# A change to a kernel

A Trainium2 kernel in raw Bass. Each change is traced through the code before it is run; then its result is given, and at the end why.

## The inputs

The reference program's inputs, by name, type and shape:

~~~text
L0_attn_x: float32 [8, 1024, 256]
L0_attn_Wq: float32 [256, 256]
L0_attn_Wk: float32 [256, 256]
L0_attn_Wv: float32 [256, 256]
L0_attn_Wo: float32 [256, 256]
L0_ffn_q_node_w: float32 [15, 256]
L0_ffn_q_node_b: float32 [15]
L0_ffn_q_w1: float32 [16, 256, 64]
L0_ffn_q_b1: float32 [16, 64]
L0_ffn_q_w2: float32 [16, 64, 256]
L0_ffn_q_b2: float32 [16, 256]
L0_ffn_k_node_w: float32 [15, 256]
L0_ffn_k_node_b: float32 [15]
L0_ffn_k_w1: float32 [16, 256, 64]
L0_ffn_k_b1: float32 [16, 64]
L0_ffn_k_w2: float32 [16, 64, 256]
L0_ffn_k_b2: float32 [16, 256]
L0_ffn_v_node_w: float32 [15, 256]
L0_ffn_v_node_b: float32 [15]
L0_ffn_v_w1: float32 [16, 256, 64]
L0_ffn_v_b1: float32 [16, 64]
L0_ffn_v_w2: float32 [16, 64, 256]
L0_ffn_v_b2: float32 [16, 256]
~~~

## The kernel

This version passes the check below. Parts that the changes do not touch are left out, as marked.

~~~python
from contextlib import ExitStack
import concourse.bass as bass
from concourse import mybir
from concourse.alu_op_type import AluOpType as ALU
ACT = mybir.ActivationFunctionType
F32 = mybir.dt.float32
F32R = mybir.dt.float32r
BF16 = mybir.dt.bfloat16
P = 128
LN_EPS = 1e-5
B, S, C = 8, 1024, 256
HEADS, DH = 16, 16
WIN = 64
# ... lines 14 to 16 left out
GH = 8
DV = DH + 1
XPAD = HALO + S + (P - HALO)
VT = XPAD // P
KPAD = HALO + S + HALO
STEPS = GH * QT
SPLIT_ROWS = 6 * DH
ROWS = SPLIT_ROWS + 3
NETS = 3
LEAVES, LEAF_W = 16, 64
NODES = LEAVES - 1
NODE_PAD = 16
NCOL = NETS * LEAVES
TILE = 256
N_TILES = (B * S + LEAVES * (TILE - 1)) // TILE
TAB = 48
OUT_ROWS = N_TILES * TILE
CLEAR = 8 * P
CLEARS = 12
# ... lines 36 to 42 stand in the diff
    0: ["V0", "V1", "V2", "R3", "V3", "V4", "S0", "q0", "q1", "k0", "k1", "d0", "T0", "T1", "K0", "X0", "X1"],
    1: ["O0", "O1", "O2", "O3", "X2", "X3", "R0", "q0", "q1", "k0", "k1", "d0", "T0", "T1", "R1", "R2"],
}
START = {
    0: [0, 4, 8, 12, 16, 20, 24, 28, 32, 36, 40, 44, 45, 49, 53, 57, 61],
    1: [0, 4, 8, 12, 16, 20, 24, 28, 32, 36, 40, 44, 45, 49, 53, 61],
}
MAX_AT = (18, 34, 50, 66)
PROJ = "qkd"
WIN_LAGS = (29, 31)
EXP_LAGS, EXP2_LAG = (30, 32), 33
BASE_LAG = 34
PV_LAGS = (34, 35, 36, 37)
TOTAL_LAG, PAIR_LAG = 38, 39
VALUES_AT = (24, 45)
SUM_COPY_AT = 61
OUTSIDE = -30000.0
# ... lines 60 to 66 stand in the diff
    u = 2 * b + g
    return {
        "T": 1 <= u <= 2 * B,
        "q": 0 <= u + 1 < 2 * B, "k": 0 <= u + 1 < 2 * B, "d": 0 <= u + 1 < 2 * B,
        "X": b + 1 < B,
        "V": 0 <= b < B, "S": 0 <= b < B,
        "O": 1 <= b <= B,
        "R": 1 <= b <= B if g == 1 else 2 <= b <= B + 1,
        "K": 2 <= b <= B + 1,
    }[name[0]]
def before(kinds, b, g, j):
    n = 0
    for bb in range(-1, B + 2):
        for gg in (0, 1):
            for jj, name in enumerate(JOBS[gg]):
                if (bb, gg, jj) >= (b, g, j):
                    return n
                if name[0] in kinds and present(name, bb, gg):
                    n += 1
    return n
ALL_JOBS = "TqkXVSORK"
SPLIT_JOBS = "TqkXR"
def wait(eng, sem, value):
    if isinstance(value, int) and value <= 0:
        return
    eng.wait_ge(sem, value)
def alone(eng):
    eng.nop(nofuse=True)
def reuse(s, banks):
    return banks if s >= banks else next(n for n in range(1, STEPS + 1) if (s - n) % STEPS % banks == s % banks)
def wait_alone(eng, sem, value):
    if not isinstance(value, int) or value > 0:
        eng.wait_ge(sem, value)
        alone(eng)
class Shared:
    def __init__(self, nc, ctx):
        def sb(name, shape, dt=F32):
            return ctx.enter_context(nc.sbuf_tensor(name, shape, dt))
        self.xs = [nc.dram_tensor(f"sorted_x{n}", (IN_ROWS, C), F32).ap() for n in range(NETS)]
        self.ident = sb("ident", [P, P])
        self.neg_half = sb("neg_half", [P, QT])
        self.slot = sb("slot", [P, B, QT * NETS], mybir.dt.int32)
# ... lines 109 to 111 left out
    def scatter(self, pool, b, n, t, done):
        where = self.slot[:, b, NETS * t + n:NETS * t + n + 1]
        pool.indirect_dma_start(self.xs[n][:, :], bass.IndirectOffsetOnAxis(ap=where, axis=0),
                                self.y[:, b % 2, t, :], None, bounds_check=IN_ROWS - 1).then_inc(done, 16)
def window_attention(nc, x, w_q, w_k, w_v, w_o, nets, x1, keep):
    with ExitStack() as ctx:
        def sb(name, shape, dt=F32):
            return ctx.enter_context(nc.sbuf_tensor(name, shape, dt))
        def psum(name, shape):
            return ctx.enter_context(nc.psum_tensor(name, shape, F32))
        def sem(name):
            return ctx.enter_context(nc.semaphore(name))
        ident, neg_half, y = keep.ident, keep.neg_half, keep.y
        slot, tile_leaf, xs = keep.slot, keep.tile_leaf, keep.xs
# ... lines 126 to 144 left out
        row_max = [sb(f"row_max{g}", [P, STEPS]) for g in (0, 1)]
# ... lines 146 to 164 left out
        level1 = sb("level1", [P, QT * NETS, 2], BF16)
        level2 = sb("level2", [P, QT * NETS, 4], BF16)
        level3 = sb("level3", [P, QT * NETS, 8], BF16)
        row = rest[:, 0:QT * NCOL].rearrange("p (t l) -> p t l", l=LEAVES)
        sel = sb("sel", [P, (QT + 1) * NETS, LEAVES], BF16)
        slot_f = sb("slot_f", [P, QT * NETS])
        slot_more = sb("slot_more", [P, QT * NETS])
        state = sb("state", [P, 7, NCOL])
        count, cap, room, base, into, owner = (state[:, i] for i in range(6))
        used = state[:, 6, 0:NETS]
        got = sb("got", [P, NCOL])
        over = sb("over", [P, NCOL])
        pages = sb("pages", [P, NETS, LEAVES])
        upto = [sb(f"upto{i}", [P, NETS, LEAVES]) for i in (0, 1)]
        first = sb("first", [P, NETS, LEAVES])
        fresh = sb("fresh", [P, NCOL])
# ... lines 181 to 186 stand in the diff
        zeros = sb("zeros", [P, 2 * C])
        beyond = go[:].rearrange("p t k -> p (t k)")
        earlier = sb("earlier", [P, P], BF16)
        all_ones = sb("all_ones", [P, P], BF16)
        stats = sb("stats", [P, QT, 6])
        mean_var = sb("mean_var", [P, QT, 2])
        var_eps = sb("var_eps", [P, QT])
        rstd = sb("rstd", [P, QT])
        p_diff = [psum(f"p_diff{i}", [P, 512]) for i in range(2)]
        p_half = [psum(f"p_half{i}", [P, 512]) for i in range(3)]
        p_win = psum("p_win", [P, 512])
        p_pv = psum("p_pv", [P, 512])
        p_max = p_win[0:2 * QT, 384:512]
        p_node = p_win[:, 0:2 * NETS * NODE_PAD]
        p_raw = p_half[0][:, 0:2 * NETS * NODE_PAD]
        p_job = psum("p_job", [P, 512])
# ... lines 203 to 210 left out
        s_jdone = sem("job_results_out_of_the_bank")
# ... lines 212 to 229 left out
        s_win0 = sem("window_scores_first_half")
        s_win = sem("window_scores")
        s_e1 = sem("first_exp")
        s_ww = sem("window_weights")
        s_pv = sem("pv_done")
        s_tot = sem("totals")
        s_inv = sem("inverse")
        s_att = sem("attention_pair")
        s_vsum1 = sem("v_sum_copied")
        s_vwin = [sem(f"v_win_loaded{g}") for g in (0, 1)]
        s_stats = sem("stats_ready")
        s_mv = sem("mean_var_ready")
        s_veps = sem("var_eps_ready")
        s_rstd = sem("rstd_ready")
        s_nz = sem("routing_constants")
        s_leaf_id = sem("leaf_numbers")
# ... lines 246 to 251 stand in the diff
        s_nt = sem("nodes_transposed")
        s_nhi = sem("nodes_hi")
        s_nlo = sem("nodes_lo")
        s_rn = sem("node_scores")
        s_go = sem("decisions")
        s_tree = sem("tree_step")
        s_pick = sem("pick_step")
        s_slot = sem("slots")
        s_scat = [sem(f"x1_scattered{i}") for i in (0, 1)]
        s_norm = sem("x1_ready")
        s_store = sem("x1_stored")
        block = ctx.enter_context(nc.Block())
        def x_tiles(t, b):
            return t[bass.ds(b, 1), :, :].rearrange("o (t p) c -> p (o t) c", p=P)
        def batches(unit):
            for b in range(-1, B + 1):
# ... lines 268 to 271 left out
        def jobs(b, g, step, lag):
            if step - lag in START[g]:
                j = START[g].index(step - lag)
                name = JOBS[g][j]
                if present(name, b, g):
                    yield j, name[0], int(name[1:])
        def maxima(b, g, step, lag):
            for age in (1, 0):
                w = 2 * b + g - age
                for i in range(4):
                    if 0 <= w < 2 * B and MAX_AT[i] + lag == step + STEPS * age:
                        yield w, i, 4 * w + i
        def heads_before(t):
            return min(max((t - WIN_LAGS[1] + QT - 1) // QT, 0), 2 * B * GH)
        def maxima_before(t):
            return min(max((t - MAX_AT[0] + 2 * QT - 1) // (2 * QT), 0), 8 * B)
        def nodes(b, g, step, lag):
            for age in (1, 0):
                w = 2 * b + g - age
                for i in range(4):
                    if w % 2 and 1 <= w // 2 <= B and NODES_AT[i] + lag == step + STEPS * age:
                        yield w // 2 - 1, i, 4 * (w // 2 - 1) + i
        def nodes_start(r, i):
            return STEPS * (2 * r + 3) + NODES_AT[i]
        def nodes_before(t):
# ... lines 297 to 307 stand in the diff
                if k >= 0 and k % SCATTER_EVERY == 0 and k // SCATTER_EVERY < NETS * QT:
                    yield r, k // SCATTER_EVERY // QT, k // SCATTER_EVERY % QT
        def late(b, g, step, lag):
            for age in (1, 0):
                w = 2 * b + g - age
                for h in range(GH):
                    if 0 <= w < 2 * B and QT * h + lag == step + STEPS * age:
                        yield w, w % 2, h
        @block.sync
        def _(sp):
            for i, w in enumerate((w_q, w_k, w_v, w_o)):
                sp.dma_start(w_raw[:, i], w.rearrange("(a p) n -> p a n", p=P)).then_inc(s_w, 16)
            def unit(b, g):
                u = 2 * b + g
                if g == 0 and b == -1:
                    sp.dma_start(x_in[:], x_tiles(x, 0)).then_inc(s_x, 16)
# ... lines 324 to 338 left out
            def load_x(b):
                wait_alone(sp, s_jmm, before(ALL_JOBS, b, 0, 0))
# ... lines 341 to 346 left out
            def clear(n, k):
                wait_alone(sp, s_nz, 6)
                rows = xs[n][CLEAR * k:CLEAR * k + CLEAR, :].rearrange("(p i j) c -> p i (j c)", p=P, j=2)
                sp.dma_start(rows, zeros[:].unsqueeze(1).to_broadcast([P, CLEAR // P // 2, 2 * C])).then_inc(s_clear, 16)
# ... lines 351 to 355 left out
            def load_stack(b, g, h):
# ... lines 357 to 361 left out
                wait_alone(sp, s_diff, STEPS * u + QT * (h + 1))
                rows = slice(DH * h, DH * h + DH)
                half = SPLIT_ROWS // 2
                for parts, stack, cols in ((q_parts, q_stack, slice(0, S)),
# ... lines 366 to 369 left out
                    else:
                        sources = parts[rows, 0:1, :].to_broadcast([DH, 3, parts.shape[2]]), parts[rows, 1:4, :]
# ... lines 372 to 379 left out
        def _(pool):
# ... lines 381 to 388 left out
            const(nc.gpsimd.affine_select(out=ident[:], in_=ident[:], compare_op=ALU.not_equal, fill=1.0,
                                          base=0, pattern=[[-1, P]], channel_multiplier=1))
            const(nc.gpsimd.affine_select(out=outside[:], in_=outside[:], compare_op=ALU.is_ge, fill=OUTSIDE,
                                          base=0, pattern=[[-1, WIN]], channel_multiplier=1))
            pool.wait_ge(s_const, 4)
            const(nc.gpsimd.affine_select(out=outside[:], in_=outside[:], compare_op=ALU.is_ge, fill=OUTSIDE,
                                          base=WIN - 1, pattern=[[1, WIN]], channel_multiplier=-1))
# ... lines 396 to 424 left out
            nc.gpsimd.affine_select(out=earlier[:], in_=earlier[:], compare_op=ALU.is_ge, fill=0.0,
                                    base=-1, pattern=[[1, P]], channel_multiplier=-1).then_inc(s_nz, 1)
            nc.gpsimd.memset(zeros[:], 0.0).then_inc(s_nz, 1)
            def table(i):
                if i < LEAVES:
                    nc.gpsimd.memset(leaf_id[:, :, i:i + 1], float(i)).then_inc(s_leaf_id, 1)
            def unit(b, g):
                u = 2 * b + g
                for s in range(STEPS):
                    if b == 0:
                        table(STEPS * g + s)
# ... lines 436 to 443 left out
                    for j, kind, i in jobs(b, g, s, 3):
                        if kind in PROJ:
                            k = before(PROJ, b, g, j)
                            parts = {"q": q_parts, "k": k_parts, "d": d_parts}[kind]
                            low = 3 if kind == "q" else 1
                            cols = slice(512 * i, 512 * i + 512)
                            if kind == "d":
                                pool.wait_ge(s_drest, before("d", b, g, j) + 1)
                            else:
                                pool.wait_ge(s_jdone, before(ALL_JOBS, b, g, j) + 1)
                            alone(pool)
                            nc.gpsimd.tensor_copy(parts[:, 2, cols], rest[:]).then_inc(s_mid, 1)
                            pool.wait_ge(s_mid, k + 1)
                            nc.gpsimd.tensor_tensor(parts[:, low, cols], rest[:], parts[:, 2, cols],
                                                    ALU.subtract).then_inc(s_parts, 1)
                            copy, of = (0, 1) if kind == "q" else (3, 2)
                            nc.gpsimd.tensor_copy(parts[:, copy, cols], parts[:, of, cols]).then_inc(s_twice, 1)
                    for w, o, h in late(b, g, s, PAIR_LAG):
                        if h % 2:
                            pair(b, g, w, h // 2)
                    for r, n, t in scatters(b, g, s):
# ... lines 465 to 475 stand in the diff
                alone(pool)
                nc.gpsimd.tensor_copy(m_parts[:, 1, :], m_rest[:]).then_inc(s_mmid, 1)
                pool.wait_ge(s_mmid, k + 1)
                nc.gpsimd.tensor_tensor(m_parts[:, 2, :], m_rest[:], m_parts[:, 1, :],
                                        ALU.subtract).then_inc(s_mparts, 1)
                pool.wait_ge(s_mparts, k + 1)
                wait(pool, s_win, GH * (w - 1) + 2 * i + 2)
                alone(pool)
                for part in range(3):
                    row = SPLIT_ROWS + part
                    pool.dma_start(q_stack[row:row + 1, 2 * i:2 * i + 2, :],
                                   m_parts[:, part, :]).then_inc(s_mrow, 16)
            def values(b, g):
                pool.wait_ge(s_jdone, before(ALL_JOBS, b, 0, JOBS[0].index("V4")) + 1)
                wait(pool, s_pv, GH * (2 * b + g - 1))
                alone(pool)
# ... lines 492 to 495 left out
            def pair(b, g, w, p):
                k = 4 * w + p
                pool.wait_ge(s_inv, k + 1)
                if p == 0:
                    wait(pool, s_jdone, before(ALL_JOBS, w // 2, w % 2, JOBS[w % 2].index("T1") + 1))
                t = total[:, p % 2].rearrange("p (a q) d -> p a q d", a=2)
                r = inv[:, p % 2].rearrange("p (a q) -> p a q", a=2).unsqueeze(3).to_broadcast([P, 2, QT, DH])
                dst = att[:, :, 32 * p:32 * p + 32].rearrange("p q (a d) -> p a q d", a=2)
                for a in (0, 1):
                    ins = nc.gpsimd.tensor_tensor(dst[:, a], t[:, a, :, 0:DH], r[:, a], ALU.mult)
                ins.then_inc(s_att, 1)
            def spread(b):
                pool.wait_ge(s_mv, QT * (b + 1))
                alone(pool)
                nc.gpsimd.tensor_scalar(var_eps[:], mean_var[:, :, 1], LN_EPS, None, ALU.add).then_inc(s_veps, 1)
# ... lines 511 to 516 left out
        def _(pe):
            pe.wait_ge(s_const, 3)
            def three(out, l_hi, l_lo, r_hi, r_lo, first, last):
                for n, (l, r) in enumerate(((l_hi, r_hi), (l_lo, r_hi), (l_hi, r_lo))):
                    ins = nc.tensor.matmul(out, l, r, start=first and n == 0, stop=last and n == 2)
                return ins
            def job(b, g, j, kind, i, part):
                u = 2 * b + g
                if part == 0:
                    wait(pe, s_jdone, before(ALL_JOBS, b, g, j))
                    if JOBS[g][j - 1] == "k1":
                        wait(pe, s_kdiff, before("k", b, g, j) // 2)
# ... lines 529 to 543 left out
                if kind == "K":
                    blocks = sel[:].rearrange("p (t n) l -> p t (n l)", n=NETS)
                    ranks = p_job[:, 0:(QT + 1) * NCOL].rearrange("p (t k) -> p t k", k=NCOL)
                    if part == 0:
                        nc.tensor.matmul(ranks, earlier[:], blocks, start=True, stop=False, skip_group_check=True)
                    for t in range(4 * part, 4 * part + 4):
                        ins = nc.tensor.matmul(ranks[:, t + 1:QT + 1], all_ones[:],
                                               blocks[:, t:t + 1].to_broadcast([P, QT - t, NCOL]),
# ... lines 552 to 557 left out
                if kind in "qk":
                    w, c = PROJ.index(kind), part
# ... lines 560 to 569 left out
                if kind == "S":
                    for t in range(VT // 3 * part, VT // 3 * part + VT // 3):
                        ins = nc.tensor.matmul(p_job[:, 0:C].rearrange("p (h d) -> p h d", d=DH),
                                               ones[:].to_broadcast([P, P]),
# ... lines 574 to 582 left out
            def unit(b, g):
# ... lines 584 to 597 left out
                for s in range(STEPS):
                    if cur:
                        if s == 0:
                            scores(u, g, 0, s_diff)
                        if s + 1 < STEPS:
# ... lines 603 to 605 left out
                        if s + 1 < STEPS:
# ... lines 607 to 623 left out
            def node_scores(r, i, k):
                pe.wait_ge(s_jdone, before(ALL_JOBS, *route_job(r, i)) + 1)
# ... lines 626 to 633 left out
            def max_transpose(w, i, k):
                pe.wait_ge(s_max, STEPS * w + 2 * QT * (i + 1))
                wait(pe, s_e1, 2 * heads_before(2 * QT * k + MAX_AT[0]))
                alone(pe)
                nc.tensor.transpose(p_max, row_max[w % 2][:, 2 * QT * i:2 * QT * i + 2 * QT],
                                    ident[:]).then_inc(s_mt, 1)
            def scores(u, g, s, which):
                h, q = s // QT, s % QT
                k = STEPS * u + s
# ... lines 643 to 654 left out
            def window_scores(w, o, h, half):
# ... lines 656 to 662 left out
                nc.tensor.matmul(p_win[:].rearrange("p (i j) -> p i j", j=WIN), ident_b[:],
                                 outside[:].unsqueeze(1).to_broadcast([P, NBLK // 2, WIN]),
                                 start=True, stop=False, skip_group_check=True)
                edge = slice((512 - WIN) * half, (512 - WIN) * half + WIN)
                nc.tensor.matmul(p_win[:, edge], ident_b[:], pads[:, half:half + 1].to_broadcast([P, WIN]),
# ... lines 668 to 677 left out
            def minus_blocks(w, o, h):
# ... lines 679 to 681 left out
                nc.tensor.matmul(p_pv[:, 0:2 * QT * DV].rearrange("p (i d) -> p i d", d=DV),
                                 neg_one[:].to_broadcast([P, P]), v_win[o][:, :, h, :], start=True, stop=False,
# ... lines 684 to 703 left out
        def _(act):
# ... lines 705 to 707 left out
            def job(b, g, j, kind, i):
                u = 2 * b + g
                if kind == "d":
                    act.wait_ge(s_kdiff, before("d", b, g, j) + 1)
                    nc.scalar.activation(d_parts[:, 0, :], k_diff, ACT.Copy).then_inc(s_dhi, 1)
                    return
                act.wait_ge(s_jmm, before(ALL_JOBS, b, g, j) + 1)
# ... lines 715 to 732 left out
                if kind == "V":
# ... lines 734 to 737 left out
                    nc.scalar.activation(
                        v_tiles[:, 2 * i:2 * i + n, :, 0:DH],
                        p_job[:, 0:C * n].rearrange("p (t h d) -> p t h d", d=DH, h=HEADS),
                        ACT.Copy).then_inc(s_jdone, 1)
            def unit(b, g):
# ... lines 743 to 747 left out
                for s in range(STEPS):
                    if cur:
                        k = STEPS * u + s
# ... lines 751 to 776 left out
        def _(dve):
# ... lines 778 to 781 left out
            nc.vector.memset(v_sum[0][:, :, DH:DV], float(S))
            nc.vector.memset(sel[:, QT * NETS:, :], 0.0).then_inc(s_tree, 1)
            nc.vector.memset(state[:], 0.0).then_inc(s_state, 1)
            for w in range(4):
                dve.wait_ge(s_whi, w + 1)
                nc.vector.tensor_tensor(w_lo[:, w], w_raw[:, w], w_hi[:, w].bitcast(F32),
                                        ALU.subtract).then_inc(s_wlo, 1)
            def job(b, g, j, kind, i):
                u = 2 * b + g
                if kind == "d":
                    dve.wait_ge(s_dhi, before("d", b, g, j) + 1)
                    dve.wait_ge(s_parts, before(PROJ, b, g, j))
                    nc.vector.tensor_tensor(rest[:], k_diff, d_parts[:, 0, :], ALU.subtract).then_inc(s_drest, 1)
                elif kind in SPLIT_JOBS:
                    dve.wait_ge(s_jact, before(SPLIT_JOBS, b, g, j) + 1)
                else:
                    dve.wait_ge(s_jmm, before(ALL_JOBS, b, g, j) + 1)
                if kind == "T":
                    nc.vector.tensor_tensor(at_lo[:, 1 - g, 512 * i:512 * i + 512], p_job[:],
                                            at_hi[:, 1 - g, 512 * i:512 * i + 512].bitcast(F32),
                                            ALU.subtract).then_inc(s_jdone, 1)
                if kind == "R":
                    nc.vector.tensor_tensor(rt_lo[:], p_job[:].rearrange("p (c n) -> p c n", c=2),
                                            rt_hi[:].bitcast(F32), ALU.subtract).then_inc(s_jdone, 1)
                if kind == "K":
# ... lines 807 to 812 stand in the diff
                                            room.unsqueeze(1).to_broadcast([P, QT, NCOL]), ALU.is_ge).then_inc(s_pick, 1)
                    nc.vector.tensor_tensor(row.rearrange("p (t n) l -> p t (n l)", n=NETS), ranks,
                                            into.unsqueeze(1).to_broadcast([P, QT, NCOL]), ALU.add).then_inc(s_jdone, 1)
                if kind == "X":
                    at = HALO + 512 * (i % 2)
                    nc.vector.tensor_tensor(xt_lo[:, i // 2, at:at + 512], p_job[:],
                                            xt_hi[:, i // 2, at:at + 512].bitcast(F32),
                                            ALU.subtract).then_inc(s_jdone, 1)
                if kind in "qk":
                    if kind == "k" and i == 0:
                        dve.wait_ge(s_kfirst, before("d", b, g, j) + 1)
                    wait(dve, s_parts, before(PROJ, b, g, j))
                    parts = {"q": q_parts, "k": k_parts}[kind]
                    nc.vector.tensor_tensor(rest[:], p_job[:], parts[:, int(kind == "q"), 512 * i:512 * i + 512],
                                            ALU.subtract).then_inc(s_jdone, 1)
                    if kind == "k" and i == 1:
                        nc.vector.tensor_tensor(k_diff, k_diff, p_job[:], ALU.subtract).then_inc(s_kdiff, 1)
                if kind == "S":
                    wait(dve, s_vsum1, b)
                    nc.vector.tensor_copy(v_sum[0][:, :, 0:DH],
                                          p_job[:, 0:C].rearrange("p (h d) -> p h d", d=DH)).then_inc(s_jdone, 1)
                if kind == "O":
                    if i == 0:
                        dve.wait_ge(s_xres, 16 * b)
                    nc.vector.tensor_tensor(y[:, (b - 1) % 2, 2 * i:2 * i + 2].rearrange("p t c -> p (t c)"), p_job[:],
                                            y[:, (b - 1) % 2, 2 * i:2 * i + 2].rearrange("p t c -> p (t c)"),
                                            ALU.add).then_inc(s_jdone, 1)
            def number_pages():
                dve.wait_ge(s_nz, 5)
                nc.vector.tensor_reduce(page_no[:], earlier[:], mybir.AxisListType.X, ALU.add).then_inc(s_state, 1)
                dve.wait_ge(s_state, 2)
                nc.vector.tensor_scalar(page_no[:], page_no[:], -1.0, float(P - 1),
                                        ALU.mult, ALU.add).then_inc(s_state, 1)
            def nodes_low():
                dve.wait_ge(s_small, 16 * 2 * NETS)
                nc.vector.tensor_scalar(node_b[:], node_b[:], -1.0, None, ALU.mult)
                dve.wait_ge(s_nhi, 1)
                nc.vector.tensor_tensor(node_lo[:].rearrange("p c n -> p (c n)"), p_raw,
                                        node_hi[:].rearrange("p c n -> p (c n)").bitcast(F32),
                                        ALU.subtract).then_inc(s_nlo, 1)
# ... lines 853 to 859 stand in the diff
                    node_b[:].rearrange("p n k -> p (n k)").unsqueeze(1).to_broadcast([P, 2, NETS * NODE_PAD]),
                    ALU.is_ge).then_inc(s_go, 1)
            def tree(r, k):
                first = 1 + TREE * r
                if k == 0:
                    dve.wait_ge(s_go, 4 * (r + 1))
                    nc.vector.tensor_copy(level1[:, :, 1:2], go[:, :, 0:1]).then_inc(s_tree, 1)
                    nc.vector.tensor_scalar(level1[:, :, 0:1], go[:, :, 0:1], -1.0, 1.0,
                                            ALU.mult, ALU.add).then_inc(s_tree, 1)
                    return
                parent, nodes_of, child = ((level1[:], slice(1, 3), level2[:]), (level2[:], slice(3, 7), level3[:]),
                                           (level3[:], slice(7, 15), sel[:, 0:QT * NETS, :]))[(k - 1) // 2]
                dve.wait_ge(s_tree, first + 1 + k)
                if k % 2:
                    nc.vector.tensor_tensor(child[:, :, 1::2], parent, go[:, :, nodes_of], ALU.mult).then_inc(s_tree, 1)
                else:
# ... lines 876 to 962 stand in the diff
            def row_mean_var(b, q):
                dve.wait_ge(s_stats, QT * (b - 1) + q + 1)
                alone(dve)
                nc.vector.bn_aggr(mean_var[:, q], stats[:, q]).then_inc(s_mv, 1)
            def normalise(b, q):
                dve.wait_ge(s_rstd, b + 1)
                nc.vector.tensor_scalar(y[:, b % 2, q], y[:, b % 2, q], mean_var[:, q, 0:1], rstd[:, q:q + 1],
                                        ALU.subtract, ALU.mult).then_inc(s_norm, 1)
            def unit(b, g):
                cur = 0 <= b < B
                u = 2 * b + g
                if u == 0:
                    nodes_low()
                    number_pages()
                for s in range(STEPS):
                    h, q = s // QT, s % QT
                    if cur:
                        k = STEPS * u + s
                        dve.wait_ge(s_above, k + 1)
                        dve.wait_ge(s_half, k + 1)
                        alone(dve)
                        nc.vector.tensor_tensor_reduce(
                            out=above[:, s % 4], in0=p_half[s % 3][:], in1=above[:, s % 4], scale=1.0, scalar=-3.0e38,
                            op0=ALU.add, op1=ALU.max, accum_out=row_max[g][:, s:s + 1]).then_inc(s_max, 1)
                    if g == 1 and 1 <= b <= B and NORM_FIRST <= s < NORM_FIRST + QT:
                        normalise(b - 1, s - NORM_FIRST)
                    for w, i, k in maxima(b, g, s, 1):
                        dve.wait_ge(s_mhi, k + 1)
                        wait(dve, s_mparts, k)
                        nc.vector.scalar_tensor_tensor(m_rest[:], p_max, -1.0, m_parts[:, 0, :],
                                                       ALU.mult, ALU.subtract).then_inc(s_mrest, 1)
# ... lines 994 to 1009 left out
                    if g == 0 and 2 <= b <= B + 1 and TREE_AT <= s < TREE_AT + TREE - 1:
                        tree(b - 2, s - TREE_AT)
# ... lines 1012 to 1021 left out
            def totals(b, w, o, h):
# ... lines 1023 to 1026 left out
                if h == 0 and o == 0:
                    dve.wait_ge(s_jdone, before(ALL_JOBS, w // 2, 0, JOBS[0].index("S0")) + 1)
# ... lines 1029 to 1031 left out
                for n in (0, 1):
                    rows = slice(64 * n, 64 * n + 64)
                    ins = nc.vector.tensor_tensor(total[rows, h // 2 % 2, QT * (h % 2):QT * (h % 2) + QT, :],
                                                  bank[rows, :, n, :],
                                                  v_sum[o][rows, h, :].unsqueeze(1).to_broadcast([64, QT, DV]),
                                                  ALU.add)
                ins.then_inc(s_tot, 1)
            batches(unit)
            dve.wait_ge(s_place, PLACE * B)
            nc.vector.tensor_reduce(page_leaf[:], owner.rearrange("p (n l) -> p n l", n=NETS),
                                    mybir.AxisListType.X, ALU.add).then_inc(s_owned, 1)
# ... lines 1043 to 1056 left out
def leaf_attention(nc, x1, nets, out, keep):
    with ExitStack() as ctx:
        def sb(name, shape, dt=F32):
            return ctx.enter_context(nc.sbuf_tensor(name, shape, dt))
        def psum(name, shape):
            return ctx.enter_context(nc.psum_tensor(name, shape, F32))
        def sem(name):
            return ctx.enter_context(nc.semaphore(name))
# ... lines 1065 to 1074 left out
        w1 = [at(f"w1_{i}", arena + SLOT * i, [P, LEAVES, 5, LEAF_W], F32R) for i in (0, 1)]
        w2 = [at(f"w2_{i}", arena + SLOT * i + 20480, [P, 2, LEAVES, C], F32R) for i in (0, 1)]
        b2 = [at(f"b2_{i}", arena + SLOT * i + 53248, [P, LEAVES * C]) for i in (0, 1)]
# ... lines 1078 to 1091 left out
        tile_leaf, place = keep.tile_leaf, keep.slot
        ones_r = sb("ones_r", [P, TILE], F32R)
        b1_hi = sb("b1_hi", [P, 4, LEAF_W], F32R)
        xt2_hi = at("tile_t_hi", batch_arena + 16384, [P, 2, 2, TILE], F32R)
        xt2_lo = at("tile_t_lo", batch_arena + 20480, [P, 2, 2, TILE], F32R)
        w1s = at("w1_tile", batch_arena + 24576, [P, 2, 5, LEAF_W], F32R)
        hid = at("hid", batch_arena + 29696, [P, 2, TILE], F32R)
# ... lines 1099 to 1112 left out
        p_hid = [p_pair[0][:, 512 * i:512 * i + TILE] for i in (0, 1)]
# ... lines 1114 to 1162 left out
        def loaded(eng, table, first, count, top_value):
            _, values = nc.values_load_multi_w_load_instructions(
                table[0:1, first:first + count], [eng], min_val=0, max_val=top_value,
                skip_runtime_bounds_check_because="the tables are clamped to these bounds where they are made")
            return values
        def leaf_of(eng, values, n, i):
            if i % GROUP == 0:
                values[n] = loaded(eng, tile_leaf[:, n], i, GROUP, LEAVES - 1)
# ... lines 1171 to 1177 left out
        def weight_transfer(eng, n, k):
# ... lines 1179 to 1182 left out
            elif k < 4:
                r = 32 * (k - 2)
                dst, src = w1[s][r:r + 1, :, 4, :].bitcast(F32), c1.unsqueeze(0)
# ... lines 1186 to 1216 left out
        def value_halves(g):
            b, k = g // QT, g % QT
            at = (5, 7) if b == 0 else (3, 5)
            return [at.index(k)] if b + 1 < B and k in at else []
        def job_part(b, r):
            net, i = r // 4, r % 4
            return net, 2 * i, slice(TILE * i, TILE * i + TILE)
        @block.sync
        def _(sp):
# ... lines 1226 to 1228 left out
            for j in range(LAST):
                if j < LAST:
# ... lines 1231 to 1234 left out
                    sp.dma_start(xr[:, j % X_TILES], xs[n][TILE * i:TILE * i + TILE, :]
# ... lines 1236 to 1251 left out
        def _(pool):
# ... lines 1253 to 1274 left out
            for g in range(STEPS2):
# ... lines 1276 to 1283 left out
                alone(pool)
                nc.gpsimd.tensor_scalar(var_eps[:, g % 2:g % 2 + 1], mean_var[:, g % 2, 1:2], LN_EPS, None,
                                        ALU.add).then_inc(s_veps, 1)
# ... lines 1287 to 1290 left out
        def _(pe):
            def three(out_, l_hi, l_lo, r_hi, r_lo, first, last):
                for n, (l, r) in enumerate(((l_hi, r_hi), (l_lo, r_hi), (l_hi, r_lo))):
                    ins = nc.tensor.matmul(out_, l, r, start=first and n == 0, stop=last and n == 2)
                return ins
            leaves = {}
            def tile_transposes(j):
                pe.wait_ge(s_xl[j % X_TILES], 16 * (j // X_TILES + 1))
                wait(pe, s_flo, j - 1)
                for c in (0, 1):
                    for t in (0, 1):
                        ins = nc.tensor.transpose(p_one[j % 2][:, TILE * c + P * t:TILE * c + P * t + P],
# ... lines 1303 to 1330 left out
            def qk_transposes(b, r):
# ... lines 1332 to 1336 left out
                for c in (0, 1):
                    for t in (0, 1):
                        ins = nc.tensor.transpose(p_qk[:, TILE * c + P * t:TILE * c + P * t + P],
# ... lines 1340 to 1398 left out
        def _(act):
# ... lines 1400 to 1422 left out
            def stage(j):
# ... lines 1424 to 1426 left out
                flat = w1[n % 2][:].rearrange("p l k h -> p (l k h)").bitcast(F32)
                src = flat[:, bass.ds(leaf * (5 * LEAF_W), 5 * LEAF_W)]
# ... lines 1429 to 1449 left out
            def store(j):
                n, i = ITEMS[j]
                act.wait_ge(s_ev, j + 1)
                act.dma_start(ys[n][TILE * i:TILE * i + TILE, :].rearrange("(p j) c -> p j c", p=P),
# ... lines 1454 to 1501 left out
        def _(dve):
            dve.wait_ge(s_set, SETUP)
            nc.vector.memset(ones_r[:].bitcast(F32), 1.0).then_inc(s_ones, 1)
            def piece(n, k):
                dve.wait_ge(s_whi[n], k + 1)
                hi, lo = weight_piece(n, k)
                nc.vector.tensor_tensor(lo, lo.bitcast(F32), hi.bitcast(F32), ALU.subtract).then_inc(s_wlo[n], 1)
                if k < 4:
                    ls = slice(4 * k, 4 * k + 4)
                    dve.wait_ge(s_bhi[n], 2 * k + 2)
                    nc.vector.tensor_tensor(w1[n % 2][32:33, ls, 4, :], w1[n % 2][32:33, ls, 4, :].bitcast(F32),
                                            b1_hi[32:33].bitcast(F32), ALU.subtract).then_inc(s_blo[n], 1)
# ... lines 1514 to 1516 left out
            def tile_lo(j):
                dve.wait_ge(s_fhi, j + 1)
                nc.vector.tensor_tensor(xt2_lo[:, j % 2].rearrange("p c n -> p (c n)"), p_one[j % 2][:],
                                        xt2_hi[:, j % 2].rearrange("p c n -> p (c n)").bitcast(F32),
                                        ALU.subtract).then_inc(s_flo, 1)
            def hidden(j):
                dve.wait_ge(s_hhi, j + 1)
                rows = slice(0, LEAF_W)
                nc.vector.scalar_tensor_tensor(hid[LEAF_W:P, j % 2], p_hid[j % 2][rows], 0.0,
                                               hid[rows, j % 2].bitcast(F32), ALU.max,
                                               ALU.subtract).then_inc(s_hlo, 1)
            def evacuate(j):
# ... lines 1529 to 1534 left out
                nc.vector.tensor_tensor(yo[:, j % 3], p_y[j % 2].rearrange("p (t c) -> p t c", t=2),
                                        b2[n % 2][:, bass.ds(leaf * C, C)].unsqueeze(1).to_broadcast([P, 2, C]),
                                        ALU.add).then_inc(s_ev, 1)
            def qk_part(b, r):
                net, _, cols = job_part(b, r)
                dve.wait_ge(s_qhi, QK_JOBS * b + r + 1)
                nc.vector.tensor_tensor(qk_lo[b % 2][:, net, :, cols], p_qk[:].rearrange("p (c n) -> p c n", c=2),
                                        qk_hi[b % 2][:, net, :, cols].bitcast(F32), ALU.subtract).then_inc(s_qlo, 1)
            def val_part(b, half):
                dve.wait_ge(s_vhi, 2 * b + half + 1)
                ts = slice(4 * half, 4 * half + 4)
                nc.vector.tensor_tensor(val_lo[b % 2][:, ts], raw[b % 2][:, 2, ts], val_hi[b % 2][:, ts].bitcast(F32),
                                        ALU.subtract).then_inc(s_vlo, 1)
# ... lines 1548 to 1560 left out
            def normalise(g):
                dve.wait_ge(s_rstd, g + 1)
                nc.vector.tensor_scalar(y[:, g % 4], y[:, g % 4], mean_var[:, g % 2, 0:1], rstd[:, g % 2:g % 2 + 1],
                                        ALU.subtract, ALU.mult).then_inc(s_norm, 1)
            for g in range(STEPS2 + 3):
# ... lines 1566 to 1569 left out
                if g < STEPS2:
# ... lines 1571 to 1574 left out
                    nc.vector.tensor_scalar(neg_top[:, g % 2:g % 2 + 1], top[:, g % 2:g % 2 + 1],
                                            -(C ** -0.5), None, ALU.mult).then_inc(s_ntop, 1)
                if 1 <= g <= STEPS2:
                    for j in (0, 1):
# ... lines 1579 to 1581 left out
                        nc.vector.tensor_tensor(lo, p_one[j][:], hi.bitcast(F32), ALU.subtract).then_inc(s_plo, 1)
# ... lines 1583 to 1589 left out
                if 2 <= g < STEPS2 + 2:
# ... lines 1591 to 1594 left out
                    nc.vector.scalar_tensor_tensor(y[:, q % 4], p_out[:, 0:C], inv_mass[:, q % 2:q % 2 + 1],
                                                   y[:, q % 4], ALU.mult, ALU.add).then_inc(s_y, 1)
# ... lines 1597 to 1599 left out
                    alone(dve)
# ... lines 1601 to 1623 left out
~~~

## The check

Each version is built for the chip and then run in the instruction-level simulator with its race detector on. The run must end, and the outputs must be finite and agree with the reference within bounds. A version can fail by a data race, a semaphore race, a deadlock, NaN or inf, wrong values, a read of memory that it has not written, or a refusal by the build. The simulator fills memory that was never written with NaN and refuses most reads of bytes that still belong to an earlier tile.

## Change 1, to the kernel above

~~~diff
--- before.py
+++ after.py
@@ -36,7 +36,8 @@
 IN_ROWS = CLEARS * CLEAR
 TREE = 8
 PICK = 2
-PLACE = 35
+PLACE = 10
+PAGE = 30
 SETUP = 3
 PIECES = 6
 JOBS = {
@@ -60,7 +61,8 @@
 STATS_LAGS = 3, 4, 5
 SPREAD_AT, NORM_FIRST = 18, 20
 NODES_AT = (42, 58, 74, 90)
-TREE_AT, PLACE_AT, SCATTER_AT, SCATTER_EVERY = 27, 56, 82, 4
+TREE_AT, PLACE_AT, SCATTER_AT, SCATTER_EVERY = 27, 56, 74, 4
+PLACE_STEPS = [0, 1, 2, 13, 14, 15, 17, 65, 66, 67]
 STACK_INC = 16 * 6
 CONSTANTS = 19
 def present(name, b, g):
@@ -181,6 +183,7 @@
         more = sb("more", [P, NCOL])
         step_a = sb("step_a", [P, NCOL])
         step_b = sb("step_b", [P, NCOL])
+        step_c = sb("step_c", [P, NCOL])
         leaf_id = sb("leaf_id", [P, NETS, LEAVES])
         page_no = sb("page_no", [P, 1])
         page_leaf = sb("page_leaf", [P, NETS])
@@ -246,6 +249,7 @@
         s_clear = sem("pages_cleared")
         s_state = sem("state_cleared")
         s_place = sem("place_step")
+        s_page = sem("page_step")
         s_owned = sem("page_leaf_ready")
         s_lt = sem("page_leaf_transposed")
         s_small = sem("nodes_loaded")
@@ -297,11 +301,18 @@
             return len([r for r in range(B) for i in range(4) if nodes_start(r, i) < t])
         def route_job(r, i):
             return (r + 1, 1, JOBS[1].index(f"R{i}")) if i < 3 else (r + 2, 0, JOBS[0].index("R3"))
+        def paging(b, g, step):
+            for r in range(B):
+                now = STEPS * (2 * b + g - 2 * (r + 2)) + step - PLACE_AT
+                for k in range(PAGE):
+                    if k // 2 == now:
+                        yield r, k
         def placing(b, g, step):
             for r in range(B):
-                k = STEPS * (2 * b + g - 2 * (r + 2)) + step - PLACE_AT
-                if 0 <= k < PLACE:
-                    yield r, k
+                now = STEPS * (2 * b + g - 2 * (r + 2)) + step - PLACE_AT
+                for k in range(PLACE):
+                    if PLACE_STEPS[k] == now:
+                        yield r, k
         def scatters(b, g, step):
             for r in range(B - 1):
                 k = STEPS * (2 * b + g - 2 * (r + 2)) + step - SCATTER_AT
@@ -465,11 +476,68 @@
                         pool.wait_ge(s_slot, r + 1)
                         pool.wait_ge(s_clear, 16 * NETS * CLEARS)
                         keep.scatter(pool, r, n, t, s_scat[r % 2])
+                    for r, k in paging(b, g, s):
+                        new_pages(r, k)
                     if s == SUM_COPY_AT and g == 0 and 0 <= b < B:
                         pool.wait_ge(s_jdone, before(ALL_JOBS, b, 0, JOBS[0].index("S0")) + 1)
                         wait(pool, s_tot, 2 * GH * b)
                         alone(pool)
                         nc.gpsimd.tensor_copy(v_sum[1][:], v_sum[0][:, GH:HEADS, :]).then_inc(s_vsum1, 1)
+            def new_pages(r, k):
+                pages_, first_ = (t[:].rearrange("p n l -> p (n l)") for t in (pages, first))
+                if k == 0:
+                    pool.wait_ge(s_state, 1)
+                    pool.wait_ge(s_jdone, before(ALL_JOBS, r + 2, 0, JOBS[0].index("K0")) + 1)
+                    wait(pool, s_place, PLACE * r)
+                else:
+                    pool.wait_ge(s_page, PAGE * r + k)
+                alone(pool)
+                if k == 0:
+                    nc.gpsimd.tensor_tensor(over[:], got[:], room, ALU.subtract).then_inc(s_page, 1)
+                if k == 1:
+                    nc.gpsimd.tensor_scalar(pages_, over[:], 0.0, None, ALU.is_gt).then_inc(s_page, 1)
+                if k in (2, 4, 6):
+                    nc.gpsimd.tensor_scalar(step_a[:], over[:], float(TILE * k // 2), None, ALU.is_gt).then_inc(s_page, 1)
+                if k in (3, 5, 7):
+                    nc.gpsimd.tensor_tensor(pages_, pages_, step_a[:], ALU.add).then_inc(s_page, 1)
+                if 8 <= k < 16:
+                    by = 1 << (k - 8) // 2
+                    of = pages if k < 10 else upto[(k - 10) // 2 % 2]
+                    to = upto[(k - 8) // 2 % 2]
+                    if k % 2 == 0:
+                        nc.gpsimd.tensor_copy(to[:, :, 0:by], of[:, :, 0:by]).then_inc(s_page, 1)
+                    else:
+                        nc.gpsimd.tensor_tensor(to[:, :, by:], of[:, :, by:], of[:, :, 0:LEAVES - by],
+                                                ALU.add).then_inc(s_page, 1)
+                if k == 16:
+                    nc.gpsimd.tensor_tensor(first[:], upto[1][:], pages[:], ALU.subtract).then_inc(s_page, 1)
+                if k == 17:
+                    nc.gpsimd.tensor_tensor(first[:], first[:], used.unsqueeze(2).to_broadcast([P, NETS, LEAVES]),
+                                            ALU.add).then_inc(s_page, 1)
+                if k == 18:
+                    nc.gpsimd.tensor_tensor(used, used, upto[1][:, :, LEAVES - 1], ALU.add).then_inc(s_page, 1)
+                if k == 19:
+                    nc.gpsimd.tensor_scalar(fresh[:], first_, float(TILE), None, ALU.mult).then_inc(s_page, 1)
+                if k == 20:
+                    nc.gpsimd.tensor_tensor(fresh[:], fresh[:], cap, ALU.subtract).then_inc(s_page, 1)
+                if k == 21:
+                    nc.gpsimd.tensor_tensor(more[:], fresh[:], base, ALU.subtract).then_inc(s_page, 1)
+                if k == 22:
+                    nc.gpsimd.tensor_scalar(step_a[:], pages_, 0.0, None, ALU.is_gt).then_inc(s_page, 1)
+                if k == 23:
+                    nc.gpsimd.tensor_tensor(step_a[:], step_a[:], more[:], ALU.mult).then_inc(s_page, 1)
+                if k == 24:
+                    nc.gpsimd.tensor_tensor(base, base, step_a[:], ALU.add).then_inc(s_page, 1)
+                if k == 25:
+                    nc.gpsimd.tensor_scalar(step_a[:], pages_, float(TILE), None, ALU.mult).then_inc(s_page, 1)
+                if k == 26:
+                    nc.gpsimd.tensor_tensor(cap, cap, step_a[:], ALU.add).then_inc(s_page, 1)
+                if k == 27:
+                    nc.gpsimd.tensor_tensor(count, count, got[:], ALU.add).then_inc(s_page, 1)
+                if k == 28:
+                    nc.gpsimd.tensor_tensor(room, cap, count, ALU.subtract).then_inc(s_page, 1)
+                if k == 29:
+                    nc.gpsimd.tensor_tensor(into, count, base, ALU.add).then_inc(s_page, 1)
             def max_rows(w, i, k):
                 pool.wait_ge(s_mrest, k + 1)
                 wait(pool, s_mrow, 48 * k)
@@ -807,6 +875,7 @@
                     r = b - 2
                     wait(dve, s_parts, before(PROJ, b, g, j))
                     wait(dve, s_place, PLACE * r)
+                    wait(dve, s_page, PAGE * r)
                     ranks = p_job[:, 0:QT * NCOL].rearrange("p (t k) -> p t k", k=NCOL)
                     nc.vector.tensor_copy(got[:], p_job[:, QT * NCOL:(QT + 1) * NCOL]).then_inc(s_pick, 1)
                     nc.vector.tensor_tensor(beyond.rearrange("p (t k) -> p t k", k=NCOL), ranks,
@@ -853,7 +922,7 @@
             def decide(r, i, k):
                 dve.wait_ge(s_rn, k + 1)
                 dve.wait_ge(s_tree, 1 + TREE * r)
-                wait(dve, s_place, PLACE * r)
+                wait(dve, s_place, PLACE * (r - 1) + 4)
                 nc.vector.tensor_tensor(
                     go[:, 2 * NETS * i:2 * NETS * i + 2 * NETS].rearrange("p (t n) k -> p t (n k)", n=NETS),
                     p_node.rearrange("p (t k) -> p t k", t=2),
@@ -876,87 +945,44 @@
                     nc.vector.tensor_tensor(child[:, :, 0::2], parent, child[:, :, 1::2],
                                             ALU.subtract).then_inc(s_tree, 1)
             def place(r, k):
-                flat = [t[:].rearrange("p n l -> p (n l)") for t in (pages, first)]
+                pages_, first_ = (t[:].rearrange("p n l -> p (n l)") for t in (pages, first))
                 chosen = sel[:, 0:QT * NETS, :]
                 if k == 0:
                     dve.wait_ge(s_pick, PICK * (r + 1))
-                    dve.wait_ge(s_state, 3)
-                    dve.wait_ge(s_leaf_id, LEAVES)
                     dve.wait_ge(s_jdone, before(ALL_JOBS, r + 2, 0, JOBS[0].index("K0")) + 1)
-                else:
-                    dve.wait_ge(s_place, PLACE * r + k)
-                if k == 0:
-                    nc.vector.tensor_tensor(over[:], got[:], room, ALU.subtract).then_inc(s_place, 1)
+                    nc.vector.tensor_tensor(row, row, chosen, ALU.mult).then_inc(s_place, 1)
+                    return
+                dve.wait_ge(s_place, PLACE * r + k)
                 if k == 1:
-                    nc.vector.tensor_scalar(flat[0], over[:], 0.0, None, ALU.is_gt).then_inc(s_place, 1)
-                if 2 <= k < 5:
-                    nc.vector.scalar_tensor_tensor(flat[0], over[:], float(TILE * (k - 1)), flat[0],
-                                                   ALU.is_gt, ALU.add).then_inc(s_place, 1)
-                if 5 <= k < 13:
-                    by = 1 << (k - 5) // 2
-                    of = pages if k < 7 else upto[(k - 7) // 2 % 2]
-                    to = upto[(k - 5) // 2 % 2]
-                    if k % 2:
-                        nc.vector.tensor_copy(to[:, :, 0:by], of[:, :, 0:by]).then_inc(s_place, 1)
-                    else:
-                        nc.vector.tensor_tensor(to[:, :, by:], of[:, :, by:], of[:, :, 0:LEAVES - by],
-                                                ALU.add).then_inc(s_place, 1)
-                if k == 13:
-                    nc.vector.tensor_tensor(first[:], upto[1][:], pages[:], ALU.subtract).then_inc(s_place, 1)
-                if k == 14:
-                    nc.vector.tensor_tensor(first[:], first[:], used.unsqueeze(2).to_broadcast([P, NETS, LEAVES]),
-                                            ALU.add).then_inc(s_place, 1)
-                if k == 15:
-                    nc.vector.tensor_tensor(used, used, upto[1][:, :, LEAVES - 1], ALU.add).then_inc(s_place, 1)
-                if k == 16:
-                    nc.vector.scalar_tensor_tensor(fresh[:], flat[1], float(TILE), cap,
-                                                   ALU.mult, ALU.subtract).then_inc(s_place, 1)
-                if k == 17:
-                    nc.vector.tensor_tensor(more[:], fresh[:], base, ALU.subtract).then_inc(s_place, 1)
-                if k == 18:
-                    nc.vector.tensor_tensor(row, row, chosen, ALU.mult).then_inc(s_place, 1)
-                if k == 19:
                     nc.vector.tensor_reduce(slot_f[:], row, mybir.AxisListType.X, ALU.add).then_inc(s_place, 1)
-                if k == 20:
+                if k == 2:
                     nc.vector.tensor_tensor(beyond, beyond, chosen.rearrange("p t l -> p (t l)"),
                                             ALU.mult).then_inc(s_place, 1)
-                if k == 21:
+                if k == 3:
+                    dve.wait_ge(s_page, PAGE * r + 22)
                     nc.vector.tensor_tensor(row.rearrange("p (t n) l -> p t (n l)", n=NETS),
                                             beyond.rearrange("p (t k) -> p t k", k=NCOL),
                                             more[:].unsqueeze(1).to_broadcast([P, QT, NCOL]), ALU.mult).then_inc(s_place, 1)
-                if k == 22:
+                if k == 4:
                     nc.vector.tensor_reduce(slot_more[:], row, mybir.AxisListType.X, ALU.add).then_inc(s_place, 1)
-                if k == 23:
+                if k == 5:
                     nc.vector.tensor_tensor(slot_f[:], slot_f[:], slot_more[:], ALU.add).then_inc(s_place, 1)
-                if k == 24:
-                    nc.vector.tensor_scalar(step_a[:], flat[0], 0.0, None, ALU.is_gt).then_inc(s_place, 1)
-                if k == 25:
-                    nc.vector.scalar_tensor_tensor(cap, flat[0], float(TILE), cap,
-                                                   ALU.mult, ALU.add).then_inc(s_place, 1)
-                if k == 26:
-                    nc.vector.tensor_tensor(count, count, got[:], ALU.add).then_inc(s_place, 1)
-                if k == 27:
-                    nc.vector.tensor_tensor(room, cap, count, ALU.subtract).then_inc(s_place, 1)
-                if k == 28:
-                    nc.vector.tensor_tensor(step_a[:], step_a[:], more[:], ALU.mult).then_inc(s_place, 1)
-                if k == 29:
-                    nc.vector.tensor_tensor(base, base, step_a[:], ALU.add).then_inc(s_place, 1)
-                if k == 30:
-                    nc.vector.tensor_tensor(into, count, base, ALU.add).then_inc(s_place, 1)
-                if k == 31:
-                    nc.vector.scalar_tensor_tensor(step_b[:], flat[1], page_no[:, 0:1], flat[0],
+                if k == 6:
+                    nc.vector.tensor_copy(slot[:, r, :], slot_f[:]).then_inc(s_slot, 1)
+                    dve.wait_ge(s_page, PAGE * (r + 1))
+                    dve.wait_ge(s_state, 3)
+                    dve.wait_ge(s_leaf_id, LEAVES)
+                    nc.vector.scalar_tensor_tensor(step_b[:], first_, page_no[:, 0:1], pages_,
                                                    ALU.subtract, ALU.add).then_inc(s_place, 1)
-                if k == 32:
-                    nc.vector.scalar_tensor_tensor(step_a[:], flat[1], page_no[:, 0:1],
+                if k == 7:
+                    nc.vector.scalar_tensor_tensor(step_c[:], first_, page_no[:, 0:1],
                                                    leaf_id[:].rearrange("p n l -> p (n l)"),
                                                    ALU.is_le, ALU.mult).then_inc(s_place, 1)
-                if k == 33:
-                    nc.vector.scalar_tensor_tensor(step_a[:], step_b[:], 0.0, step_a[:],
+                if k == 8:
+                    nc.vector.scalar_tensor_tensor(step_c[:], step_b[:], 0.0, step_c[:],
                                                    ALU.is_gt, ALU.mult).then_inc(s_place, 1)
-                if k == 34:
-                    nc.vector.tensor_tensor(owner, owner, step_a[:], ALU.add).then_inc(s_place, 1)
-                if k == 24:
-                    nc.vector.tensor_copy(slot[:, r, :], slot_f[:]).then_inc(s_slot, 1)
+                if k == 9:
+                    nc.vector.tensor_tensor(owner, owner, step_c[:], ALU.add).then_inc(s_place, 1)
             def row_stats(b, g, j, q):
                 dve.wait_ge(s_jdone, before(ALL_JOBS, b, g, j) + 1)
                 nc.vector.bn_stats(stats[:, q], y[:, (b - 1) % 2, q]).then_inc(s_stats, 1)
~~~

### Trace

1. Hunks in order.
   - Constants: `PLACE` goes from 35 to 10, and `PAGE = 30` is new.
   - `SCATTER_AT` goes from 82 to 74, and `PLACE_STEPS` gives the ten offsets.
   - New SBUF tile `step_c` [P, 48] and new semaphore `s_page`.
   - New generator `paging`; `placing` is rewritten.
   - Pool gains `new_pages`, 30 instructions on `got`, `over`, `pages`, `upto`, `first`, `fresh`, `more`, `step_a` and slices of `state`.
   - The K job on Vector gains a wait on `s_page`.
   - The wait in `decide` becomes `PLACE * (r - 1) + 4`.
   - `place` shrinks to ten steps on `row`, `beyond`, `slot_f`, `slot_more`, `slot`, `step_b`, `step_c` and `owner`.

2. Generators. `STEPS` = 8*8 = 64. For r = 0 the origin is step 56 of unit (2,0). `paging` gives k = 0,1 at offset 0, k = 2,3 at offset 1, and k = 28,29 at offset 14, which is step 6 of (2,1). `placing` gives k = 0 at step 56, k = 3 at offset 13 (step 5 of g = 1), k = 6 at offset 17 (step 9), and k = 9 at offset 67 (step 59). For r = 7 the unit is (9,1), which the old offsets up to 34 also reached, and the printed `for s in range(STEPS)` covers step 59. Ten indices and ten offsets agree, so `s_place` reaches `PLACE * B` = 80.

3. Arithmetic of the moved chain.
   - Thresholds: `float(TILE * k // 2)` for k = 2, 4, 6 is 256, 512, 768, equal to the old `TILE * (k - 1)` for 2, 3, 4.
   - Scan: k = 8,9 use by = 1, pages into upto[0]; 10,11 use by = 2, upto[0] into upto[1]; 12,13 use by = 4, upto[1] into upto[0]; 14,15 use by = 8, upto[0] into upto[1].
   - `first` reads upto[1], the last one written.
   - `fresh` = first*256 - cap is taken at 19 and 20, before cap grows at 26; `more` is taken at 21, before base grows at 24. `room` and `into` come after their inputs.
   The values match the old chain.

4. Order inside Pool. Each k > 0 has `pool.wait_ge(s_page, PAGE * r + k)`, so k waits for all earlier increments: k = 1 at r = 1 needs 31, which is 30 plus k = 0. Consecutive Pool instructions are therefore separated by a completion wait. Only Pool increments `s_page` and only Vector increments `s_place`; all uses are monotone.

5. Is `got` ready for Pool at k = 0? Pool waits only on `s_jdone` for K0, which is attached to the third Vector instruction, while `got` comes from the first with `s_pick`. The Trainium skill's PSUM page describes Vector's queue as strict FIFO with updates fired at completion of the carrying instruction. `totals` likewise puts one increment on the last of two Vector writes. `room` and `into` have been read by those same earlier instructions, so Pool's writes at 28 and 29 come later. `wait_ge(s_state, 1)` covers the memset of `state`.

6. Can the next K job overwrite `got` or read old `room`? It waits `s_page` at `PAGE * r`: 0 for r = 0 (skipped), 30 for r = 1, 210 for r = 7. Those are all of the previous batch's steps. Closed.

7. Can Pool overwrite what Vector still reads? `place` reads `more` at k = 3, `first_` at k = 6 and 7, and `pages_` at k = 6. Pool's k = 0 for r+1 waits `s_place` at `PLACE * (r + 1)`, after k = 9. In the other direction, k = 3 waits `PAGE * r + 22`, which is after k = 21 wrote `more`; k = 6 waits `PAGE * (r + 1)`. `step_a` is now Pool's alone and `step_c` Vector's alone; k = 7 writes `step_c` before k = 8 reads it. `owner` is slice 5 of `state`, bytes which Pool never touches.

8. Removed waits in `place`. `s_state` 3 and `s_leaf_id` moved to k = 6, just before the first use of `page_no`; `leaf_id` is first used at k = 7. Those at k = 0 were not needed for `row` and `chosen`. `s_pick` and `s_jdone` remain there. k = 2 reads `beyond` after `s_pick` reached 2*(r+1).

9. `decide` overwrites `go`, which is `beyond`. Old: all of batch r-1. New: `PLACE * (r - 1) + 4`, which means k = 0 to 3 complete. The last reader of `beyond` is k = 3; `place` reads `sel` at k = 0 and 2. r = 0 gives -6 and is skipped; r = 1 gives 4; r = 7 gives 64. `tree` rewrites `sel` only after `s_go`, which follows this wait. Closed.

10. `row` is part of `rest`. Its users are k = 0, 1, 3 and 4, the last at offset 14, step 6 of g = 1. The next job that writes `rest` is q0, starting at step 28 of g = 1. X0 and X1 starting at 57 and 61 write `xt_lo`. k = 5 already waits for k = 4. The old chain reached step 14, so the margin grows.

11. Slots. k = 6 waits `s_place` at 10r+6, so the add of k = 5 has landed before `tensor_copy(slot[:, r, :], ...)` increments `s_slot`. Scatters of r begin at 74, that is step 10 of g = 1, and wait `s_slot` at r+1, which Vector gives in step 9. `y` of batch r was normalised by Vector in unit (r+1,1), steps 20 to 27, ahead of the slot copy on the same queue.

12. Deadlock question: Vector step 9 waits Pool step 6, and Pool step 10 waits Vector step 9. Pool step 56 waits K0, started at step 53, which Vector must finish by its own step 56 `place`. K0 in turn waits `s_parts` from d0, whose Pool part runs at 44+3 = 47. k = 3 at Vector step 5 needs Pool k = 21, at step 2. Pool up to step 2 needs totals that Vector makes at lag 38, one before `PAIR_LAG` 39. Every edge named here points to an earlier step. `s_clear` is waited 8 steps sooner for r = 0; the schedule of `clear` lies in left-out lines, so that edge is not checked.

13. Operands. All of Pool's new tensors are SBUF F32; `p_job` is still copied into `got` by Vector, so Pool meets no PSUM. `tensor_scalar` with one op and broadcast `tensor_tensor` inputs already run on Pool; the comparison `ALU.is_gt` in `tensor_scalar` is new there, and the Trainium skill does not say it is barred. `step_c` adds 192 bytes per partition, and there is one more semaphore.

14. Weighing. Every transfer between Pool and Vector has a counted wait in both directions. The riskiest access is `decide` overwriting `beyond` under its weakened wait; the value 10(r-1)+4 is exactly the completion of k = 3, the last reader. What remains is the unprinted clear schedule and Pool's comparison op. The forecast is a pass.

Verdict before the run: it passes the check (chance of passing: 83 in 100).

### Result

The version passed the check. It also gave the right result on a Trainium2 chip.

## Why change 1 passed

A near version failed with a data race:

~~~text
RaceCondition: Single-core race (core 0)
WRITE(state) without proper synchronization with prior op READ(state) which is DVE instruction #3009, but this WRITE is only synchronized with DVE instructions through #3008.
Prior Instruction I-27423 : DVE TensorTensor out=[dt.bfloat16@go_set:[[384, 128], [1, 384]]] in=[dt.float32@p_job_set:[[512, 128], [1, 384]], dt.float32@state_set+96:[[336, 128], [0, 8], [1, 48]]] op=AluOpType.is_ge  update:S[pick_step]++1
Current Instruction I-4597 :  PL TensorTensor out=[dt.float32@state_set+96:[[336, 128], [1, 48]]] in=[dt.float32@state_set+48:[[336, 128], [1, 48]], dt.float32@state_set:[[336, 128], [1, 48]]] op=AluOpType.subtract  update:S[page_step]++1
~~~

From that version to this one:

~~~diff
--- before.py
+++ after.py
@@ -488,5 +488,5 @@
                 if k == 0:
                     pool.wait_ge(s_state, 1)
-                    pool.wait_ge(s_pick, PICK * r + 1)
+                    pool.wait_ge(s_jdone, before(ALL_JOBS, r + 2, 0, JOBS[0].index("K0")) + 1)
                     wait(pool, s_place, PLACE * r)
                 else:
~~~

The weakest point is Pool's first step per batch, since Pool later rewrites `room` and `into`, slices of `state` that Vector's K job reads. That job issues three instructions: the copy to `got` (`s_pick`), the `is_ge` reading `room` (`s_pick`), and the add reading `into` (`s_jdone`). The passing line `pool.wait_ge(s_jdone, before(ALL_JOBS, r + 2, 0, JOBS[0].index("K0")) + 1)` waits for the third. The PSUM page of the Trainium skill states that VectorE's queue is strict FIFO and that engine-attached updates fire on completion, so all three reads have ended.

The near version waits `s_pick` at `PICK * r + 1`: the `got` copy alone. That covers `got`, which k = 0 reads, but not the later write. The message shows it: the writer I-4597 is Pool's subtract into `state_set+96` from `+48` and `+0`, which is k = 28, `room = cap - count`; 96 = 2 x 48 is slice 2. The reader I-27423 is the `is_ge` with `update:S[pick_step]++1`. Pool is synchronised through DVE #3008, likely the `got` copy, one short of #3009. The write to `into` at k = 29 was likely equally open; the message does not name it.

The rule comes from the message and code: a wait that Pool passes before the overwrite must cover the last reader of the bytes overwritten.

The trace in hindsight. Step 5 decided it: it asked about `got`, then noted that `room` and `into` "have been read by those same earlier instructions", the very pair the near version leaves open. The third instruction carries `s_jdone` and itself reads `into`. Recounted and sound: k = 28 at step 6, k = 21 at step 2, `PLACE * (r - 1) + 4` giving 4 at r = 1 and 64 at r = 7. Step 12 left the `s_clear` edge to left-out lines and took the totals' place from lag constants; the pass settles both in the simulator. Step 13's doubt about `ALU.is_gt` on Pool is settled by the build, the simulator and the chip run.

To carry over. When a chain moves from Vector to Pool, check that its opening wait, or a later wait ahead of the overwrite, covers the last Vector read of every buffer the chain later overwrites, not only the write of the buffer it reads first.
